# A change to a kernel

A Trainium2 kernel in raw Bass. Each change is traced through the code before it is run; then its result is given, and at the end why.

## The inputs

The reference program's inputs, by name, type and shape:

~~~text
x: float32 [6250, 256]
src: int32 [100000]
dst: int32 [100000]
edge_attr_128: float32 [100000, 128]
edge_attr_32: float32 [100000, 32]
edge_weight: float32 [100000]
L0_gnn_Wq: float32 [256, 256]
L0_gnn_bq: float32 [256]
L0_gnn_Wk: float32 [256, 256]
L0_gnn_bk: float32 [256]
L0_gnn_Wv: float32 [256, 256]
L0_gnn_bv: float32 [256]
L0_gnn_Wo: float32 [256, 256]
L0_gnn_bo: float32 [256]
L0_gnn_W1: float32 [256, 512]
L0_gnn_b1: float32 [512]
L0_gnn_W2: float32 [512, 256]
L0_gnn_b2: float32 [256]
L0_gnn_bn1_g: float32 [256]
L0_gnn_bn1_b: float32 [256]
L0_gnn_bn2_g: float32 [256]
L0_gnn_bn2_b: float32 [256]
L1_gnn_W_n2m: float32 [128, 256]
L1_gnn_b_n2m: float32 [128]
L1_gnn_W_r2m: float32 [128, 32]
L1_gnn_b_r2m: float32 [128]
L1_gnn_W_lin1: float32 [128, 128]
L1_gnn_W_lin2: float32 [128, 128]
L1_gnn_b_lin2: float32 [128]
L1_gnn_W_m2n: float32 [256, 128]
L2_gnn_Wn: float32 [256, 256]
L2_gnn_bn: float32 [256]
L2_gnn_We: float32 [256, 128]
L2_gnn_be: float32 [256]
L2_gnn_attn: float32 [1, 1, 256]
L3_gnn_W: float32 [256, 256]
L3_gnn_b: float32 [256]
~~~

## The kernel

This version passes the check below. Parts that the changes do not touch are left out, as marked.

~~~python
from contextlib import ExitStack
import numpy as np
import concourse.bass as bass
from concourse import mybir
F32 = mybir.dt.float32
BF16 = mybir.dt.bfloat16
I32 = mybir.dt.int32
ALU = mybir.AluOpType
ACT = mybir.ActivationFunctionType
AX_X = mybir.AxisListType.X
DVE_ENGINE = mybir.EngineType.DVE
PE_ENGINE = mybir.EngineType.PE
# ... lines 13 to 15 left out
P = 128
N_NODES, N_EDGES = 6250, 100000
D = 256
HEADS, HEAD_DIM = 8, 32
# ... lines 20 to 22 left out
NB = -(-N_NODES // P)
# ... lines 24 to 28 left out
G = 8
RING = 4
# ... lines 31 to 50 left out
ROW0 = D + HEADS
ACC_W = D + 2 * HEADS + 1
ROW2 = D + 2
CHUNK = 448
# ... lines 55 to 61 stand in the diff
    at, end = {}, 0
    for name, w in widths:
        at[name] = (end, end + w)
        end += w
# ... lines 66 to 89 left out
def inside(n):
    return not isinstance(n, int) or n < BATCHES
def later(n, than=0):
    return not isinstance(n, int) or n > than
# ... lines 94 to 103 left out
def build(nc, inp, out):
    top = ExitStack()
    with top:
        carriers = nc.alloc_semaphore("carriers")
        held = []
        def sem(name):
            held.append(nc.alloc_semaphore(name))
            return held[-1]
# ... lines 112 to 115 left out
        def sb(stack, name, shape, dt=F32):
            return stack.enter_context(nc.sbuf_tensor(name, shape, dt))
# ... lines 118 to 125 left out
        banks = top.enter_context(nc.psum_tensor("banks", [P, 8, 512], F32))
        const = sb(top, "const", [P, CONST_W])
        cols = sb(top, "cols", [P, COLS_W])
        X = sb(top, "X", [P, NB, D])
# ... lines 130 to 148 left out
        scores = sb(top, "scores", [P, NB, HEADS])
        reach = sb(top, "reach", [G * HEADS, BATCHES, 2, G])
# ... lines 151 to 166 left out
        qkv_w, qkv_w_in = sb(first, "qkv_w", [P, 6 * D]), sem("qkv_w_in")
# ... lines 168 to 176 left out
        coef_steps, coef_root = sem("coef_steps"), sem("coef_root")
        restart_out, where_out = sem("restart_out"), sem("where_out")
        def coef_sums(dve, first, end, done):
# ... lines 180 to 183 left out
            v.tensor_tensor(diff, even_mean, odd_mean, ALU.subtract)
# ... lines 185 to 199 left out
        st = ExitStack()
        with st:
# ... lines 202 to 204 left out
            before = sb(st, "before", [P, GROUPS, NB + 1])
# ... lines 206 to 221 left out
            prep_in, const_in, cols_in, dst_in, src_in, x_in, bias_in = (sem(n) for n in (
                "prep_in", "const_in", "cols_in", "dst_in", "src_in", "x_in", "bias_in"))
            dst_parts, src_parts = sem("dst_parts"), sem("src_parts")
            tiles_placed, lasts_free, firsts_spread = sem("tiles_placed"), sem("lasts_free"), sem("firsts_spread")
            idx_dve = sem("idx_dve")
            picked, counted, placed = sem("picked"), sem("counted"), sem("placed")
            changes, ends_spread, src_kept = sem("changes"), sem("ends_spread"), sem("src_kept")
            where_turned, where_ready = sem("where_turned"), sem("where_ready")
            restart_ready = sem("restart_ready")
            with nc.Block() as blk:
# ... lines 232 to 234 left out
                def _(dve):
# ... lines 236 to 257 left out
                    def split(to, of, loaded, parts):
# ... lines 259 to 263 left out
                        v.tensor_tensor(end_parts[:, to, 1, :, :], end_f[:, to, :, :], end_parts[:, to, 0, :, :], ALU.subtract).then_inc(parts, 1)
# ... lines 265 to 418 left out
        def first_node_stage():
            st = ExitStack()
            with st:
# ... lines 422 to 429 left out
                wgt_in, cut_steps, sine_done = sem("n0_wgt_in"), sem("n0_cut_steps"), sem("n0_sine_done")
                (bias_in, cleared, row_taken, chain, rest_stats, h_ready, turned, hT_ready, product, row_ready, reach_steps) = (sem(f"n0_{n}") for n in (
                    "bias_in", "cleared", "row_taken", "chain", "rest_stats", "h_ready", "turned", "hT_ready", "product", "row_ready", "reach_steps"))
                row_free = [sem(f"n0_stored{u}") for u in range(ROWS_OUT)]
                with nc.Block() as blk:
# ... lines 435 to 448 left out
                    def _(pool):
# ... lines 450 to 452 left out
                        def keep_scores(b, u, _):
                            nc.gpsimd.tensor_copy(acc[:, bass.ds(b, 1), :].squeeze(1), nothing[:, :])
                            pool.wait_ge(row_ready, ready(b))
                            nc.gpsimd.tensor_copy(scores[:, bass.ds(b, 1), :].squeeze(1), row[:, u, D:ROW0]).then_inc(row_taken, 1)
                        each(ROWS_OUT, pool, NB, keep_scores)
                    @blk.scalar
                    def _(act):
                        act.sem_inc(h_ready, 2)
                        act.sem_inc(hT_ready, 2)
                        def normed(b):
# ... lines 463 to 465 left out
                            nc.scalar.activation(h[:, b % 2, :], X[:, b, :], ACT.Relu, bias=nbias[:, b:b + 1], scale=rstd[:, b:b + 1]).then_inc(h_ready, 1)
                        normed(0)
                        for b in range(NB):
                            if b == EARLY - 2:
                                coef_roots(act, EARLY, NB, COEF_STEPS)
                            if b == 40:
                                act.wait_ge(cut_steps, 4)
                                nc.scalar.activation(wgt[:, :, :], turn[:, :, :], ACT.Sin, scale=float(np.pi)).then_inc(sine_done, 1)
# ... lines 474 to 477 left out
                            nc.scalar.copy(hT[:, b % 2, :, :], banks[:, b % 2, 0:D].rearrange("p (f n) -> p f n", f=2)).then_inc(hT_ready, 1)
# ... lines 479 to 503 left out
                    def _(dve):
                        v = nc.vector
                        dve.sem_inc(row_ready, 2)
                        def row_of(b):
# ... lines 508 to 517 left out
                            v.tensor_reduce(row[:, u, D:ROW0], qk[:, w, 0:D].rearrange("p (h c) -> p h c", h=HEADS), AX_X, ALU.add).then_inc(row_ready, 1)
                        GH = G * HEADS
# ... lines 520 to 528 left out
                        def own_keys(d, line, first):
                            dve.wait_ge(reach_steps, 2)
                            v.tensor_tensor(near[0:GH, d, :, :], by_batch(line, first)[0:GH], of_tile, ALU.mult).then_inc(reach_steps, 1)
                        def sum_own_keys(d):
                            dve.wait_ge(reach_steps, 4 + d)
                            v.tensor_reduce(own_key[0:GH, d, :], near[0:GH, d, :, :], AX_X, ALU.add).then_inc(reach_steps, 1)
                        def other_keys(d, line, first):
                            dve.wait_ge(reach_steps, 6)
                            v.tensor_tensor(near[0:GH, d, :, :], by_batch(line, first)[0:GH],
                                            own_key[0:GH, d, :].unsqueeze(2).broadcast_to([GH, BATCHES, G]), ALU.not_equal).then_inc(reach_steps, 1)
# ... lines 539 to 547 left out
                        def whole_turns():
                            dve.wait_ge(cut_steps, 2)
                            v.tensor_scalar(wgt[:, :, :], wgt[:, :, :], ROUNDER, None, ALU.subtract).then_inc(cut_steps, 1)
                        def parts_of_turns():
                            dve.wait_ge(cut_steps, 3)
                            v.tensor_tensor(turn[:, :, :], turn[:, :, :], wgt[:, :, :], ALU.subtract).then_inc(cut_steps, 1)
# ... lines 554 to 562 left out
                        def cutoff_rest(c):
                            dve.wait_ge(cut_steps, 7 + 2 * c)
                            v.tensor_tensor(cut[:, :, :], cut[:, :, :], cut_parts[:, c, :, :], ALU.subtract).then_inc(cut_steps, 1)
# ... lines 566 to 628 left out
        def load_blocks(engine, n):
            return nc.values_load_multi_w_load_instructions(
                batch_row[0:1, bass.ds(n, 1), 0:G].squeeze(1), engines=[engine], min_val=0, max_val=NB - 1,
                skip_runtime_bounds_check_because="clamped when they were made")[1]
        class RowAhead:
# ... lines 634 to 636 left out
            def read(self, n):
                if not inside(n):
                    return
                self.blocks = nc.values_load_multi_w_load_instructions(
                    batch_row[0:1, bass.ds(n, 1), 0:self.count].squeeze(1), engines=[DVE_ENGINE], min_val=0, max_val=NB - 1,
# ... lines 642 to 650 left out
        def of_node(ap, b):
            return ap[:, bass.ds(b, 1), :].squeeze(1)
# ... lines 653 to 660 left out
        def add_tile(dve, j, q, block, summed_tile, added, width, turn=4):
            dve.wait_ge(summed_tile, summed(j, q))
            dve.wait_ge(added, j * G + q + 4)
            at = acc[:, bass.ds(block, 1), 0:width].squeeze(1)
            nc.vector.tensor_tensor(at, at, banks[:, 2 + q % turn, 0:width], ALU.add).then_inc(added, 1)
        def softmax_edges(tag, table, row_w, sum_w, heads, node_work=None):
            many = heads > 1
            slope = ATT0_SLOPE if many else ATT2_SLOPE
            GH = G * heads
            ring_w = max(row_w, sum_w)
            st = ExitStack()
            with st:
# ... lines 673 to 675 left out
                restart = sb(st, f"{tag}_restart", [GH, 2, FLAGS], BF16)
                maxes = sb(st, f"{tag}_maxes", [GH, P])
                tops = sb(st, f"{tag}_tops", [GH, NEIGHBOURS])
                carry = sb(st, f"{tag}_carry", [GH, 2])
                val = sb(st, f"{tag}_val", [P, GH])
                sums = sb(st, f"{tag}_sums", [P, 3, GH])
                leaky = sb(st, f"{tag}_leaky", [P, RING, 3, GH])
                power = sb(st, f"{tag}_power", [P, 2, GH])
# ... lines 684 to 691 stand in the diff
                else:
                    weight = sb(st, f"{tag}_weight", [P, RING, G])
                    weighted_hot = sb(st, f"{tag}_weighted_hot", [P, 2, G, P])
                node = node_work(st) if node_work else None
                gathered = [sem(f"{tag}_gathered{u}") for u in range(RING)]
                restart_in = [sem(f"{tag}_restart_in{u}") for u in range(2)]
                (apart_ready, hot_ready, val_ready, val_turned, scan_fwd, scan_ready, max_turned, leaky_ready, power_ready, ends_ready, exp_ready,
                 tops_ready, tops_spread, carry_ready, scan_on_ready, weighted, delta_ready, scale_ready, scaled, summed_tile, added, logit_ready) = (sem(f"{tag}_{n}") for n in (
                     "apart_ready", "hot_ready", "val_ready", "val_turned", "scan_fwd", "scan_ready", "max_turned", "leaky_ready",
                     "power_ready", "ends_ready", "exp_ready", "tops_ready", "tops_spread", "carry_ready", "scan_on_ready", "weighted", "delta_ready", "scale_ready", "scaled", "summed_tile", "added", "logit_ready"))
# ... lines 702 to 708 stand in the diff
                spread_psum = banks[:, 0, P:P + NEIGHBOURS]
                carry_psum = spread_psum[0:GH, :]
                max_psum = banks[:, 0, MAX_AT:MAX_AT + GH]
                leads = ident[0:GH, :] if many else const_("lead")[0:G * HEADS, :]
                same_head = const_("same_head")[0:GH, :] if many else ones[0:GH, :]
                of_last = const_(f"of_tile{heads}")[0:GH, G - 1:G]
                top_of_tile = const_(f"tops{heads}")[0:GH, :].rearrange("p (d c) -> p d c", d=2)
                with nc.Block() as blk:
                    @blk.gpsimd
                    def _(pool):
                        gather_batches(pool, table, row_w, rows, gathered, summed_tile, cutoff_picked if many else None)
                    @blk.sync
                    def _(sp):
# ... lines 722 to 731 left out
                        def batch(j, r, k=None, last=None):
                            if many:
                                if inside(j + 2):
                                    load_rows(j + 2, r % 2)
                                load(j, r % 2)
                            elif inside(j + 2):
# ... lines 738 to 757 left out
                    def _(act):
                        if many:
                            act.sem_inc(apartT_ready, 2)
                        def one_hot(n, u):
                            if later(n):
                                act.wait_ge(hot_ready, n)
                            for q in range(G):
                                last = nc.scalar.activation(apart[:, q, :], iota_n, ACT.Abs, bias=dst_loc[:, bass.ds(n * G + q, 1)], scale=-1.0)
                            last.then_inc(apart_ready, 1)
                            act.wait_ge(apart_ready, n + 1)
                            nc.scalar.activation(hot[:, u, :, :], apart[:, :, :], ACT.Relu, bias=ones[:, 0:1], scale=-1.0).then_inc(hot_ready, 1)
                        def one_hotT(n, w):
                            act.wait_ge(node_rows_ready[w], (n - w) * 8 + 16)
                            if later(n):
                                act.wait_ge(hotT_ready, n)
                            nc.scalar.activation(apartT[:, :, :], node_rows_in[:, w, :, :], ACT.Abs, bias=const_("minus_p")).then_inc(apartT_ready, 1)
                            act.wait_ge(apartT_ready, ready(n))
# ... lines 775 to 780 stand in the diff
                            nc.scalar.activation(sums[:, 1, :], at_dst[:, :], ACT.Copy, scale=2.0).then_inc(own_ready, 1)
                        def exponent(n, u):
                            act.wait_ge(power_ready, n + 1)
                            if many:
                                to = rows[:, u, :, D:D + 2 * HEADS].rearrange("p t (c h) -> p c t h", c=2)
                                nc.scalar.activation(to, power[:, :, :].rearrange("p c (t h) -> p c t h", t=G), ACT.Exp)
                                if later(n):
                                    act.wait_ge(weighted, 2 * n)
                                nc.scalar.activation(banks[:, 1, 0:GH], power[:, 0, :], ACT.Exp).then_inc(exp_ready, 1)
                            else:
# ... lines 791 to 794 left out
                                for q in range(G):
                                    nc.scalar.activation(weighted_hot[:, u % 2, q, :], hot[:, u, q, :], ACT.Copy, scale=weight[:, u, q:q + 1]).then_inc(weighted, 1)
                            if many:
                                act.wait_ge(leaky_ready, n + 2)
                                nc.scalar.activation(ends[:, u, 0, :], leaky[:, u, 2, 0:heads], ACT.Copy, scale=same_first[:, bass.ds(n, 1)])
                                nc.scalar.activation(ends[:, u, 1, :], leaky[:, (u - 1) % RING, 2, GH - heads:GH], ACT.Copy,
                                                     scale=same_last[:, bass.ds(n, 1)]).then_inc(ends_ready, 1)
                        def rescaling(n):
                            act.wait_ge(delta_ready, n + 1)
                            if later(n):
                                act.wait_ge(scaled, n)
                            nc.scalar.activation(scale_to[:, :], banks[:, 6, 0:heads], ACT.Exp).then_inc(scale_ready, 1)
                        for n in range(3):
                            one_hot(n, n)
                        act.wait_ge(hot_ready, 3)
# ... lines 810 to 818 stand in the diff
                            even = r % 2 == 0
                            if many and inside(j + 1):
                                own_logit(j + 1)
                            if inside(j + 3):
# ... lines 823 to 825 left out
                            if even and last is not None:
                                node.act_norm(act, last, load_ranked(ACT_ENGINE, last))
                            if not even and last is not None:
# ... lines 829 to 834 stand in the diff
                                node.act_keep(act, last)
                            if inside(j + 1):
                                rescaling(j + 1)
# ... lines 838 to 850 left out
                            node.act_own(act, end, b_end)
                    @blk.tensor
                    def _(pe):
                        pe.sem_inc(summed_tile, RING * G)
                        def dst_side(n, blocks, first, end):
# ... lines 856 to 868 stand in the diff
                            pe.wait_ge(val_ready, n + 1)
                            pe.sem_inc(carriers, 1)
                            nc.tensor.transpose(scan_psum, val[:, :], ident).then_inc(val_turned, 1)
                        def spread_tops(n):
                            pe.wait_ge(tops_ready, 2 * n + 2)
                            nc.tensor.matmul(spread_psum, leads, reach[:, bass.ds(n, 1), :, :].squeeze(1).rearrange("p d c -> p (d c)"), start=True, stop=False)
                            nc.tensor.matmul(spread_psum, same_head, tops[:, :], start=False, stop=True).then_inc(tops_spread, 1)
                        def turn_max(n):
                            pe.wait_ge(scan_ready, ready(n))
                            pe.sem_inc(carriers, 1)
                            nc.tensor.transpose(max_psum, maxes[:, :], ident[0:GH, 0:GH]).then_inc(max_turned, 1)
                        def delta(n, u):
                            pe.wait_ge(hot_ready, n + 1)
                            pe.wait_ge(ends_ready, n + 1)
                            if later(n):
# ... lines 884 to 914 left out
                        def batch(j, r, k=None, last=None):
                            u, un = r, (r + 1) % RING
                            more, still = inside(j + 1), inside(j + 2)
                            blocks = load_blocks(PE_ENGINE, j + 2) if many and still else None
# ... lines 919 to 925 left out
                            if many and still:
                                dst_side(j + 2, blocks, 0, 3)
# ... lines 928 to 931 left out
                            if many and still:
                                dst_side(j + 2, blocks, 3, G)
                            sums_of(j, u, 5)
                            sums_of(j, u, 6)
                            if still:
# ... lines 937 to 952 left out
                    def _(dve):
# ... lines 954 to 957 left out
                        v.memset(leaky[:, :, :, :], 0.0)
                        v.memset(hot[:, RING - 1, :, :], 0.0)
                        if many:
# ... lines 961 to 980 stand in the diff
                                dve.wait_ge(logit_ready, n + 1)
                                v.tensor_tensor(val[:, :].rearrange("p (t h) -> p t h", t=G), rows[:, u, :, D:ROW0],
                                                at_dst[:, :].rearrange("p (t h) -> p t h", t=G), ALU.max).then_inc(val_ready, 1)
                            else:
                                v.tensor_tensor(sums[:, 0, :].unsqueeze(2), rows[:, u, :, D + 1:D + 2], edge_q[:, bass.ds(n * G, G)].unsqueeze(2), ALU.add).then_inc(logit_ready, 1)
                                dve.wait_ge(logit_ready, n + 1)
                                v.scalar_tensor_tensor(val[:, :], sums[:, 0, :], slope, sums[:, 0, :], ALU.mult, ALU.max).then_inc(val_ready, 1)
                        def scan_tiles(n, w):
                            dve.wait_ge(val_turned, n + 1)
# ... lines 990 to 995 left out
                        def tile_tops(n):
                            dve.wait_ge(scan_on_ready, n + 1)
                            ends_of = maxes[:, 0:P:P - 1][:, ::-1].unsqueeze(2).broadcast_to([GH, 2, G - 1])
                            v.tensor_tensor(tops[:, 1:NEIGHBOURS - 1].rearrange("p (d c) -> p d c", d=2), top_of_tile, ends_of, ALU.mult).then_inc(tops_ready, 1)
                        def carries(n):
                            dve.wait_ge(tops_spread, n + 1)
                            v.tensor_reduce(carry[:, :], carry_psum.rearrange("p (d c) -> p d c", d=2), AX_X, ALU.max).then_inc(carry_ready, 1)
# ... lines 1003 to 1007 left out
                            v.scalar_tensor_tensor(maxes[:, :], restart[:, w, 2 * P:3 * P], carry[:, 1:2], maxes[:, :], ALU.add, ALU.max).then_inc(scan_ready, 1)
                        def keep_top(n):
                            dve.wait_ge(scan_ready, ready(n))
                            v.tensor_scalar(tops[:, 0:1], maxes[:, P - 1:P], of_last, None, ALU.mult).then_inc(tops_ready, 1)
                        top_of = max_psum
                        def logit(n, u):
                            dve.wait_ge(logit_ready, n + 1)
                            v.tensor_tensor(sums[:, 0, :].rearrange("p (t h) -> p t h", t=G), rows[:, u, :, D:ROW0],
                                            at_dst[:, :].rearrange("p (t h) -> p t h", t=G), ALU.add)
                        def take_max(n, u):
                            dve.wait_ge(max_turned, n + 1)
                            if many:
                                v.tensor_tensor(sums[:, 2, :], top_of, at_dst[:, :], ALU.add).then_inc(sums_ready, 1)
                            else:
                                if later(n):
                                    dve.wait_ge(exp_ready, n)
                                v.tensor_tensor(power[:, 0, :], val[:, :], top_of, ALU.subtract).then_inc(power_ready, 1)
                                v.tensor_copy(leaky[:, u, 2, :], top_of).then_inc(leaky_ready, 1)
                        def leak(n, u):
                            dve.wait_ge(sums_ready, n + 1)
                            dve.wait_ge(own_ready, n + 1)
                            v.scalar_tensor_tensor(leaky[:, u, :, :], sums[:, :, :], slope, sums[:, :, :], ALU.mult, ALU.max).then_inc(leaky_ready, 1)
                        def powers(n, u):
                            dve.wait_ge(leaky_ready, n + 2)
                            if many:
                                v.tensor_tensor(power[:, :, :], leaky[:, u, 0:2, :], leaky[:, u, 2, :].unsqueeze(1).broadcast_to([P, 2, GH]),
                                                ALU.subtract).then_inc(power_ready, 1)
                                return
                            v.tensor_scalar(ends[:, u, 0, :], leaky[:, u, 2, 0:1], same_first[:, bass.ds(n, 1)], None, ALU.mult)
                            v.tensor_scalar(ends[:, u, 1, :], leaky[:, (u - 1) % RING, 2, GH - 1:GH], same_last[:, bass.ds(n, 1)], None, ALU.mult).then_inc(ends_ready, 1)
                        def weigh(n, u, half):
                            dve.wait_ge(exp_ready, n + 1)
                            to = rows[:, u, half * G // 2:(half + 1) * G // 2, 0:D].rearrange("p t (h c) -> p t h c", h=HEADS)
                            e = banks[:, 1, half * GH // 2:(half + 1) * GH // 2].rearrange("p (t h) -> p t h", t=G // 2)
                            v.tensor_tensor(to, to, e.unsqueeze(3).broadcast_to([P, G // 2, HEADS, HEAD_DIM]), ALU.mult).then_inc(weighted, 1)
                        def rescale(j, block):
                            dve.wait_ge(scale_ready, j + 1)
                            dve.wait_ge(added, j * G + 4)
                            if many:
                                num = acc[:, bass.ds(block, 1), 0:D].squeeze(1).rearrange("p (h c) -> p h c", h=HEADS)
                                den = acc[:, bass.ds(block, 1), D:D + 2 * HEADS].squeeze(1).rearrange("p (c h) -> p c h", c=2)
                                v.tensor_tensor(num, num, scale_to[:, :].unsqueeze(2).broadcast_to([P, HEADS, HEAD_DIM]), ALU.mult)
                                v.tensor_tensor(den, den, scale_to[:, :].unsqueeze(1).broadcast_to([P, 2, HEADS]), ALU.mult).then_inc(scaled, 1)
                            else:
                                at = acc[:, bass.ds(block, 1), 0:sum_w].squeeze(1)
# ... lines 1053 to 1057 left out
                            tile_tops(n)
                        def all_maxima(n, w):
                            carries(n)
                            join_first(n, w)
# ... lines 1062 to 1072 stand in the diff
                        if many:
                            logit(0, 0)
                        take_max(0, 0)
# ... lines 1076 to 1083 stand in the diff
                            weigh(0, 0, 1)
                        tile_maxima(1, 1)
                        def batch(j, r, k=None, last=None):
                            u, un = r, (r + 1) % RING
                            more, still = inside(j + 1), inside(j + 2)
                            blocks = ahead.blocks
                            even = r % 2 == 0
                            if not many:
                                b, b_last = blocks[G], blocks[G + 1]
                            def add(q):
                                add_tile(dve, j, q, blocks[q], summed_tile, added, sum_w)
                            rescale(j, blocks[0])
# ... lines 1096 to 1113 left out
                                if many:
                                    leak(j + 1, un)
                            if k is not None and not even:
                                node.dve_aggregate(dve, k)
# ... lines 1118 to 1135 stand in the diff
                            if many and more:
                                weigh(j + 1, un, 1)
                            ahead.read(j + 1)
                            if k is not None and not even:
                                node.dve_refine(dve, k, 1)
                            add(7)
                            if still:
# ... lines 1143 to 1165 left out
        def plain_edges(tag, table, width, filtered, node_work):
            st = ExitStack()
            with st:
# ... lines 1169 to 1179 left out
                gathered = [sem(f"{tag}_gathered{u}") for u in range(RING)]
                hot_ready, summed_tile, added, columns_ready = (sem(f"{tag}_{n}") for n in ("hot_ready", "summed_tile", "added", "columns_ready"))
                if filtered:
                    edge_ready = [sem(f"{tag}_edge_in{u}") for u in range(RING)]
                    (scaled_ready, turned, scaledT_ready, filters, filtered_rows, logits, products, w_in, attn_ready,
                     we_attn_psum, we_attn_ready) = (sem(f"{tag}_{n}") for n in (
# ... lines 1186 to 1192 left out
                with nc.Block() as blk:
# ... lines 1194 to 1221 left out
                    def _(act):
                        if filtered:
                            act.sem_inc(scaledT_ready, 1)
                        def keep_scaledT(n, w):
                            act.wait_ge(turned, n + 1)
                            act.wait_ge(filters, free(n))
                            nc.scalar.copy(scaledT[:, w, :, :], banks[0:3 * (RADIAL + 1), 6, 0:3 * P].rearrange("p (g e) -> p g e", g=3)).then_inc(scaledT_ready, 1)
                        def scale_radial(n, u, w):
                            act.wait_ge(edge_ready[u], arrived(n, u))
                            if later(n, 1):
                                act.wait_ge(turned, n - 1)
                            act.sem_inc(carriers, 1)
                            nc.scalar.copy(scaled[:, w, :, RADIAL:].squeeze(2), cutoff[:, bass.ds(n * G, G)])
                            for q in range(G):
                                last = nc.scalar.activation(scaled[:, w, q, 0:RADIAL], edge_in[:, u, q, EDGE_DIM:], ACT.Copy, scale=cutoff[:, bass.ds(n * G + q, 1)])
# ... lines 1237 to 1244 left out
                        def batch(j, r, k=None, last=None):
                            if filtered and inside(j + 2):
# ... lines 1247 to 1352 left out
                    def _(dve):
# ... lines 1354 to 1383 left out
                        def edge_logits(n):
                            dve.wait_ge(products, n + 1)
                            v.tensor_reduce(edge_q[:, bass.ds(n * G, G)], logit_part[:, :, :], AX_X, ALU.add).then_inc(logits, 1)
# ... lines 1387 to 1394 left out
                        def batch(j, u, k=None, last=None):
                            un, u2 = (u + 1) % RING, (u + 2) % RING
                            blocks = ahead.blocks
# ... lines 1398 to 1478 left out
        def layer0_tail():
            st = ExitStack()
            with st:
# ... lines 1482 to 1487 left out
                weights_in = [sem(f"{name}_in") for name in ("wo", "w1", "w2", "w_n2m")]
# ... lines 1489 to 1491 left out
        def attention_out(RT, part, whole, scaling, weights, weights_in):
            st = ExitStack()
            with st:
# ... lines 1495 to 1503 left out
                steps, root = sem("ao_steps"), sem("ao_root")
                values_in = [sem(f"ao_values_in{u}") for u in range(2)]
                own_part, with_sum, att_ready, turned, attT_ready, h_ready, product, kept = (sem(f"ao_{n}") for n in (
                    "own_part", "with_sum", "att_ready", "turned", "attT_ready", "h_ready", "product", "kept"))
                bn_steps, bn_root = sem("ao_bn_steps"), sem("ao_bn_root")
                DEG_STEP = 2
                with nc.Block() as blk:
# ... lines 1511 to 1519 left out
                    def _(act):
# ... lines 1521 to 1527 left out
                        def prepare(b, u):
                            act.wait_ge(product, free(b))
                            nc.scalar.activation(h[:, u, :], X[:, bass.ds(b, 1), :].squeeze(1), ACT.Relu,
                                                 bias=nbias[:, bass.ds(b, 1)], scale=rstd[:, bass.ds(b, 1)]).then_inc(h_ready, 1)
                            act.wait_ge(turned, ready(b))
                            nc.scalar.copy(attT[:, u, :, :], banks[:, u, 0:D].rearrange("p (f n) -> p f n", f=2)).then_inc(attT_ready, 1)
# ... lines 1534 to 1569 left out
                    def _(dve):
# ... lines 1571 to 1598 left out
                        def block(b, u, more):
                            dve.wait_ge(own_part, ready(b))
                            v.tensor_tensor(att_sum[:, u, :], att_sum[:, u, :], acc[:, bass.ds(b, 1), 0:D].squeeze(1), ALU.add).then_inc(with_sum, 1)
# ... lines 1602 to 1613 left out
        def feed_forward(RT, part, whole, scaling, weights, weights_in):
            st = ExitStack()
            with st:
                w1, w2 = weights
                hidden = sb(st, "hidden", [P, 2, 4, CHUNK])
                normed, up, hidden_ready, down, merged = (sem(f"ff_{n}") for n in ("normed", "up", "hidden_ready", "down", "merged"))
                bn_steps, bn_root = sem("ff_bn_steps"), sem("ff_bn_root")
# ... lines 1621 to 1683 left out
        def add_and_filter(RT, scaling, w, w_in):
            st = ExitStack()
            with st:
# ... lines 1687 to 1692 left out
                bias_spread, folded, w12_ready = (sem(f"af_{n}") for n in ("bias_spread", "folded", "w12_ready"))
                (normed, turned, updated, steps, mean_ready, var_ready, root, h_ready, h_turned, hT_ready, product, row_ready) = (sem(f"af_{n}") for n in (
                    "normed", "turned", "updated", "steps", "mean_ready", "var_ready", "root", "h_ready", "h_turned", "hT_ready", "product", "row_ready"))
                row_free = [sem(f"af_stored{u}") for u in range(ROWS_OUT)]
# ... lines 1697 to 1699 left out
                with nc.Block() as blk:
# ... lines 1701 to 1708 left out
                    def _(act):
# ... lines 1710 to 1720 left out
                        def keep(b):
# ... lines 1722 to 1724 left out
                            nc.scalar.copy(hT[:, b % 2, :, :], banks[:, 2 + b % 2, 0:D].rearrange("p (f n) -> p f n", f=2)).then_inc(hT_ready, 1)
# ... lines 1726 to 1731 left out
                        nc.scalar.copy(w12[:, :, :], banks[:, 6, 0:3 * FILTERS].rearrange("p (f c) -> p f c", f=3)).then_inc(w12_ready, 1)
# ... lines 1733 to 1831 left out
        class GcnNode:
            def __init__(self, st):
                self.updated, self.out_done, self.part_ready, self.bias_ready = (sem(f"gc_{n}") for n in ("updated", "out_done", "part_ready", "bias_ready"))
# ... lines 1835 to 1847 left out
            def sp_store(self, sp, k):
# ... lines 1849 to 1852 left out
                sp.dma_start(out[bass.ds(b * P, LAST), :], X[0:LAST, bass.ds(b, 1), :].squeeze(1)).then_inc(self.out_done, 16)
                sp.dma_start(out[bass.ds(c * P + LAST, P - LAST), :], X[LAST:P, bass.ds(c, 1), :].squeeze(1)).then_inc(self.out_done, 16)
            def sp_end(self, sp):
                sp.wait_ge(self.out_done, 32 * NB + 32)
        class GatNode:
            def __init__(self, st):
# ... lines 1859 to 1866 left out
                (self.w_in, self.den, self.share_ready, self.part_ready, self.updated, self.steps, self.coefs, self.h_ready, self.turned, self.hT_ready,
                 self.product, self.row_ready, self.own_kept, self.stored) = (sem(f"gn_{n}") for n in (
# ... lines 1869 to 1881 left out
            def dve_share(self, dve, k, b, added, j):
                dve.wait_ge(added, j * G + 4)
                nc.vector.tensor_scalar(self.share[:, 0:1], acc[:, bass.ds(b, 1), D:D + 1].squeeze(1), 1e-16, None, ALU.add).then_inc(self.den, 1)
                dve.wait_ge(self.den, k + 1)
                nc.vector.reciprocal(self.share[:, 1:2], self.share[:, 0:1]).then_inc(self.share_ready, 1)
            def act_part(self, act, k, b):
# ... lines 1888 to 1890 left out
                nc.scalar.activation(banks[:, 7, 0:D], acc[:, bass.ds(b, 1), 0:D].squeeze(1), ACT.Relu, scale=self.share[:, 1:2]).then_inc(self.part_ready, 1)
# ... lines 1892 to 1925 left out
            def act_norm(self, act, k, b):
# ... lines 1927 to 1929 left out
                nc.scalar.activation(self.h[:, :], of_node(X, b), ACT.Relu, bias=self.norm[:, 7:8], scale=self.norm[:, 6:7]).then_inc(self.h_ready, 1)
# ... lines 1931 to 1937 left out
            def act_keep(self, act, k):
                act.wait_ge(self.turned, k + 2)
                act.sem_inc(carriers, 1)
                nc.scalar.copy(self.hT[:, :, :], banks[:, 1, 0:D].rearrange("p (f n) -> p f n", f=2)).then_inc(self.hT_ready, 1)
# ... lines 1942 to 1952 left out
            def act_own(self, act, k, b):
                act.wait_ge(self.row_ready, k + 2)
                act.sem_inc(carriers, 1)
                nc.scalar.copy(acc[:, bass.ds(b, 1), 0:D].squeeze(1), self.row[:, :]).then_inc(self.own_kept, 1)
# ... lines 1957 to 1963 left out
        class FilterNode:
            def __init__(self, st, scratch):
# ... lines 1966 to 1977 left out
                (self.w_in, self.w2_ready, self.agg_ready, self.turned, self.aggT_ready, self.lin_psum, self.lin_ready, self.to_node, self.updated,
                 self.steps, self.root, self.coefs, self.h_ready, self.h_turned, self.hT_ready, self.product, self.row_ready, self.stored, self.cleared) = (
                     sem(f"fn_{n}") for n in (
# ... lines 1981 to 2009 left out
            def act_take(self, act, k, b, added, j):
# ... lines 2011 to 2013 left out
                nc.scalar.copy(self.agg[:, :], at).then_inc(self.agg_ready, 1)
                act.wait_ge(self.agg_ready, k + 1)
                act.sem_inc(carriers, 1)
                nc.scalar.activation(at, self.agg[:, :], ACT.Copy, scale=0.0).then_inc(self.cleared, 1)
# ... lines 2018 to 2022 left out
            def act_keep_sums(self, act, k):
                act.wait_ge(self.turned, k + 1)
                act.sem_inc(carriers, 1)
                nc.scalar.copy(self.aggT[:, :], banks[:, 7, 0:P]).then_inc(self.aggT_ready, 1)
# ... lines 2027 to 2060 left out
            def act_norm(self, act, k, b):
# ... lines 2062 to 2064 left out
                nc.scalar.activation(self.h[:, :], of_node(X, b), ACT.Relu, bias=self.norm[:, 4:5], scale=self.norm[:, 3:4]).then_inc(self.h_ready, 1)
# ... lines 2066 to 2071 left out
            def act_keep(self, act, k):
                act.wait_ge(self.h_turned, k + 2)
                act.sem_inc(carriers, 1)
                nc.scalar.copy(self.hT[:, :, :], banks[:, 7, 0:D].rearrange("p (f n) -> p f n", f=2)).then_inc(self.hT_ready, 1)
# ... lines 2076 to 2138 left out
    def padded(array, rows, value=0):
# ... lines 2140 to 2183 left out
~~~

## The check

Each version is built for the chip and then run in the instruction-level simulator with its race detector on. The run must end, and the outputs must be finite and agree with the reference within bounds. A version can fail by a data race, a semaphore race, a deadlock, NaN or inf, wrong values, a read of memory that it has not written, or a refusal by the build. The simulator fills memory that was never written with NaN and refuses most reads of bytes that still belong to an earlier tile.

## Change 1, to the kernel above

~~~diff
--- before.py
+++ after.py
@@ -55,7 +55,6 @@
 CHUNKS = N_PAD // CHUNK
 SET = 2 * CHUNK // P
 NEIGHBOURS = 2 * G
-PART_W = 3 * HEADS
 MAX_AT = P + 2 * NEIGHBOURS
 FLAGS = 3 * P
 def columns(*widths):
@@ -684,8 +683,7 @@
                 scale_to = sb(st, f"{tag}_scale_to", [P, heads])
                 ends = sb(st, f"{tag}_ends", [P, RING, 2, heads])
                 if many:
-                    hotT = sb(st, f"{tag}_hotT", [P, G, P], BF16)
-                    score_parts = sb(st, f"{tag}_score_parts", [P, NB, PART_W], BF16)
+                    hotT = sb(st, f"{tag}_hotT", [P, G, P])
                     node_rows_in = sb(st, f"{tag}_node_rows", [P, 2, G, P], BF16)
                     apartT = sb(st, f"{tag}_apartT", [P, G, P], BF16)
                     at_dst = sb(st, f"{tag}_at_dst", [P, GH])
@@ -702,7 +700,6 @@
                 if many:
                     apartT_ready, hotT_ready, dst_scores, sums_ready, own_ready = (sem(f"{tag}_{n}") for n in (
                         "apartT_ready", "hotT_ready", "dst_scores", "sums_ready", "own_ready"))
-                    split_steps, parts_ready = sem(f"{tag}_split_steps"), sem(f"{tag}_parts_ready")
                     cutoff_picked, cutoff_kept = sem(f"{tag}_cutoff_picked"), sem(f"{tag}_cutoff_kept")
                     node_rows_ready = [sem(f"{tag}_node_rows_in{u}") for u in range(2)]
                 scan_psum = banks[0:GH, 0, 0:P]
@@ -775,6 +772,11 @@
                             if later(n):
                                 act.wait_ge(dst_scores, n)
                             nc.scalar.activation(hotT[:, :, :], apartT[:, :, :], ACT.Relu, bias=ones[:, 0:1], scale=-1.0).then_inc(hotT_ready, 1)
+                        def keep_dst(n):
+                            act.wait_ge(dst_scores, n + 1)
+                            if later(n):
+                                act.wait_ge(sums_ready, n)
+                            nc.scalar.copy(at_dst[:, :], banks[:, 7, 0:GH]).then_inc(logit_ready, 1)
                         def own_logit(n):
                             act.wait_ge(logit_ready, n + 1)
                             act.wait_ge(leaky_ready, n + 1)
@@ -810,9 +812,11 @@
                         if many:
                             one_hotT(0, 0)
                             one_hotT(1, 1)
+                            keep_dst(0)
                             own_logit(0)
                         exponent(0, 0)
                         if many:
+                            keep_dst(1)
                             one_hotT(2, 0)
                         rescaling(0)
                         def batch(j, r, k=None, last=None):
@@ -829,6 +833,8 @@
                                 node.act_own(act, last, load_ranked(ACT_ENGINE, last))
                             if inside(j + 1):
                                 exponent(j + 1, (r + 1) % RING)
+                            if many and inside(j + 2):
+                                keep_dst(j + 2)
                             if many and inside(j + 3):
                                 one_hotT(j + 3, (r + 3) % 2)
                             if even and last is not None:
@@ -856,13 +862,11 @@
                             if first == 0:
                                 if later(n):
                                     pe.wait_ge(logit_ready, n)
-                                if isinstance(n, int) and n == 0:
-                                    pe.wait_ge(parts_ready, 1)
                                 pe.wait_ge(hotT_ready, n + 1)
                                 pe.sem_inc(carriers, 1)
                             for q in range(first, end):
-                                last = nc.tensor.matmul(banks[:, 7, q * PART_W:(q + 1) * PART_W], hotT[:, q, :],
-                                                        score_parts[:, bass.ds(blocks[q], 1), :].squeeze(1), start=True, stop=True)
+                                last = nc.tensor.matmul(banks[:, 7, q * HEADS:(q + 1) * HEADS], hotT[:, q, :],
+                                                        scores[:, bass.ds(blocks[q], 1), :].squeeze(1), start=True, stop=True)
                             if end == G:
                                 last.then_inc(dst_scores, 1)
                         def turn_val(n):
@@ -961,20 +965,6 @@
                             v.memset(rows[:, 0:RING - 2, :, ACC_W - 1:ACC_W], 1.0)
                         v.memset(ends[:, :, :, :], 0.0).then_inc(leaky_ready, 1)
                         dve.wait_ge(leaky_ready, 1)
-                        def split_scores():
-                            part = [score_parts[:, :, c:PART_W:3] for c in range(3)]
-                            v.tensor_copy(part[0], scores[:, :, :]).then_inc(split_steps, 1)
-                            dve.wait_ge(split_steps, 1)
-                            v.tensor_tensor(scores[:, :, :], scores[:, :, :], part[0], ALU.subtract).then_inc(split_steps, 1)
-                            dve.wait_ge(split_steps, 2)
-                            v.tensor_copy(part[1], scores[:, :, :]).then_inc(split_steps, 1)
-                            dve.wait_ge(split_steps, 3)
-                            v.tensor_tensor(scores[:, :, :], scores[:, :, :], part[1], ALU.subtract).then_inc(split_steps, 1)
-                            dve.wait_ge(split_steps, 4)
-                            v.tensor_copy(part[2], scores[:, :, :]).then_inc(parts_ready, 1)
-                        def keep_dst(n):
-                            dve.wait_ge(dst_scores, n + 1)
-                            v.tensor_reduce(at_dst[:, :], banks[:, 7, 0:G * PART_W].rearrange("p (g c) -> p g c", c=3), AX_X, ALU.add).then_inc(logit_ready, 1)
                         def value(n, u):
                             dve.wait_ge(gathered[u], arrived(n, u))
                             if many:
@@ -1062,11 +1052,9 @@
                             join_last(n, w)
                             keep_top(n)
                         if many:
-                            split_scores()
                             dve.wait_ge(cutoff_picked, 1)
                             v.tensor_copy(cutoff[:, :].rearrange("p (h k) -> p h k", h=2), banks[:, 2:4, 0:HALF]).then_inc(cutoff_kept, 1)
                             v.memset(rows[:, RING - 2:RING, :, ACC_W - 1:ACC_W], 1.0)
-                            keep_dst(0)
                         value(0, 0)
                         tile_maxima(0, 0)
                         all_maxima(0, 0)
@@ -1076,8 +1064,6 @@
                         if many:
                             leak(0, 0)
                         powers(0, 0)
-                        if many:
-                            keep_dst(1)
                         value(1, 1)
                         if many:
                             weigh(0, 0, 0)
@@ -1118,18 +1104,18 @@
                             add(3)
                             if more:
                                 powers(j + 1, un)
-                            if many and still:
-                                keep_dst(j + 2)
                             if k is not None and not even:
                                 node.dve_guess(dve, k)
                             add(4)
-                            if still:
+                            if not many and still:
                                 value(j + 2, (r + 2) % RING)
                             if last is not None and not even:
                                 node.dve_row(dve, last, b_last)
                             add(5)
                             if k is not None and not even:
                                 node.dve_refine(dve, k, 0)
+                            if many and still:
+                                value(j + 2, (r + 2) % RING)
                             if many and more:
                                 weigh(j + 1, un, 0)
                             add(6)
~~~

### Trace

1. The hunks in order:
   - `PART_W` is removed.
   - `hotT` goes from BF16 to F32 `[P, G, P]`; `score_parts` is removed.
   - Semaphores `split_steps` and `parts_ready` are removed.
   - A ScalarE `keep_dst` is added: bank 7, columns 0:GH, into `at_dst`; it waits on `dst_scores` and `sums_ready` and increments `logit_ready`.
   - ACT prologue: `keep_dst(0)` before `own_logit(0)`, `keep_dst(1)` after `exponent(0, 0)`.
   - ACT batch: `keep_dst(j + 2)` between `exponent(j + 1)` and `one_hotT(j + 3)`.
   - PE `dst_side`: wait on `parts_ready` gone; 8-column outputs; moving operand is `scores`.
   - DVE: `split_scores` and its `keep_dst` removed, with their calls in prologue and batch.
   - DVE batch: for `many`, `value(j + 2)` moves from after `add(4)` to after `add(5)`.

2. Space. `hotT` grows by 8·128·2 = 2048 bytes per partition. `score_parts` was 49·24·2 = 2352 bytes. The total falls by 304 bytes.

3. Operands of the new matmul. `hotT[:, q, :]` is F32, 128 by 128. `scores[:, bass.ds(blocks[q], 1), :].squeeze(1)` is F32 by the default of `sb`, 128 by 8. Both sides have one dtype. Outputs are `q * 8:(q + 1) * 8`, so q = 7 ends at column 64 = GH, 256 bytes of one 2 KiB bank. Each matmul has `start=True, stop=True`; a start clears only written-bits, not data, as the Trainium skill's PSUM page states, so eight complete groups at disjoint columns keep their values.

4. Values. `apartT` holds |node row − p|, and Relu(1 − apartT) is 0 or 1, now in F32. The old code summed three BF16 parts of a score; the new one picks the F32 score through a one-hot column. `banks[:, 7, 0:GH]` is laid out (t, h), which is how `value` views `at_dst`: `"p (t h) -> p t h", t=G`. The layout agrees with the old reduction over c=3.

5. Who writes `scores` under that name? `keep_scores` on GpSimd copies `row[:, u, D:ROW0]` into block b of `scores` for all b through `each(ROWS_OUT, pool, NB, keep_scores)`, in an earlier block. The old `split_scores` read the same tensor as its first act, in a block opened in the same place, with no wait of its own on `row_taken`. What the block boundary emits is not printed, but PE now begins after the same boundary. The removed wait `parts_ready` guarded only `score_parts`. The subtractions that overwrote `scores` are removed as well, so no DVE write races the PE read.

6. Is bank 7 safe? PE writes batch n after `pe.wait_ge(logit_ready, n)`, so the ScalarE copy of batch n − 1 has completed. The copy waits `dst_scores >= n + 1`, incremented on the last matmul (q = 7), and matmuls complete in program order. For n = 0 there is no previous reader. Other printed bank users of the `many` path are 0, 1, 2 to 5 and 6. The bank 7 uses in `GatNode` and `FilterNode` belong to node work of other stages. No collision shows.

7. `at_dst` read after write. `value(n)` and `logit(n)` wait `logit_ready >= n + 1`; `own_logit(n)` waits the same on ScalarE. `take_max(n)` follows `value(n)` on DVE through the chain val_ready, val_turned, scan, max_turned. The increment is attached to the copy itself, so it marks completion. `logit_ready` in the `many` case had only DVE `keep_dst` as source and now has only ScalarE `keep_dst`; the `value` increment is in the `else` branch. The counts stay 1 per batch.

8. `at_dst` write after read, the new cross-engine hazard. Can `keep_dst(n)` overwrite while batch n − 1 is being read? Its wait is `sums_ready >= n`, the increment of `take_max(n - 1)`. Numbers: `keep_dst(1)` needs 1, from `take_max(0, 0)`; `keep_dst(7)` needs 7, from `take_max(6)`. `value(n - 1)` is finished by its semaphore chain. `logit(n - 1)` carries no increment but stands before `take_max(n - 1)` in the prologue; `leak` needs both with only `sums_ready`, so the batch must keep that order. The Trainium skill's PSUM page calls the VectorE queue strict FIFO, and its vector page says the next op does not start until the pipe empties absent the overlap cases; the reads of `logit` thus precede completion of `take_max`. The last reader, `own_logit(n - 1)`, is on ScalarE ahead of `keep_dst(n)`: in batch j, `own_logit(j + 1)` precedes `keep_dst(j + 2)`. Also `exponent(j + 1)` between them waits `power_ready`, which follows `leak` waiting `own_ready`, so that read has completed too. Closed.

9. Prologue for deadlock. ACT `one_hotT(0, 0)` runs; PE `dst_side(0)` needs `hotT_ready` 1 and gives `dst_scores` 1. `one_hotT(1, 1)` needs 1. `keep_dst(0)` gives `logit_ready` 1. `own_logit(0)` needs `leaky_ready` 1, from the memset. DVE goes value(0), maxima, logit, take_max, leak, powers. `exponent(0, 0)` follows `power_ready` 1; its ends part needs `leaky_ready` 2, from `leak(0)`. `keep_dst(1)` needs `dst_scores` 2: PE `dst_side(1)` needs `logit_ready` 1 and `hotT_ready` 2, both met. DVE `value(1, 1)` then needs `logit_ready` 2 and nothing earlier on ACT depends on it. `one_hotT(2, 0)` needs `dst_scores` 2. `rescaling(0)` comes after. PE prologue lines are left out; a `turn_val(1)` before `delta(0)` would still be served, since `keep_dst(1)` precedes `rescaling(0)`.

10. Middle batch j = 5. ACT: own_logit(6), one_hot(8), exponent(6), `keep_dst(7)` needing `dst_scores` 8 and `sums_ready` 7, then `one_hotT(8)` needing `dst_scores` 8. PE `dst_side(7)` needs `logit_ready` 7 (keep_dst(6), batch 4) and `hotT_ready` 8 (one_hotT(7), batch 4). DVE `take_max(6)` precedes `powers(6)`, so `exponent(6)` already implies `sums_ready` 7. DVE `value(7)` after `add(5)` waits `logit_ready` 8. PE reaches `sums_of(j, 5)` and `sums_of(j, 6)` before the later `if still:` work, so `add(5)` never waits for `value(7)`. If `turn_val(7)` stands there, `value(7)` comes before `add(6)` and `add(7)`, so PE's next sum is not needed first. `weigh(6, 0)` waits `exp_ready` 7, from `exponent(6)` ahead of `keep_dst(7)`. `delta(6)` does not need `dst_side(7)`: its `ends_ready` 7 comes in `exponent(6)`, ahead of `keep_dst(7)`. No cycle.

11. Ends. For j = BATCHES − 2, `inside(j + 2)` is false, so `keep_dst`, `dst_side` and `value` all stop together; `keep_dst` ran BATCHES times. `value` for one head keeps its old place, so the one-head path is unchanged.

12. `val` and `rows` under the moved `value`: it writes `val` later than before on the same DVE queue, behind the same earlier waits, and `tile_maxima` after `add(7)` still follows it. The write `hotT` by ScalarE waits `dst_scores >= n`, so PE has finished reading the single buffer.

13. Weighing. No fault was found. The riskiest access is the ScalarE overwrite of the single `at_dst` while DVE may read it; `act.wait_ge(sums_ready, n)` closes it, and the read of `own_logit(n - 1)` is covered by the `power_ready` wait of `exponent(n - 1)`, which follows `leak` waiting `own_ready`. Remaining doubt lies in omitted PE and DVE lines. The forecast is that the version passes.

Verdict before the run: it passes the check (chance of passing: 88 in 100).

### Result

The version passed the check.

## Why change 1 passed

A near version failed with a data race:

~~~text
PsumBankConflict: PSUM bank conflict (core 0): Activation READ(banks) and the earlier DVE READ(banks) both use PSUM bank 7, partitions 0-31, and nothing orders them: the earlier instruction is DVE instruction #350 and engine Activation is only synchronized with DVE instructions through #347.
Prior Instruction I-20249 : DVE TensorTensor wait:S[e0_dst_scores]>=1 out=[dt.float32@e0_val_set:[[64, 128], [1, 64]]] in=[dt.float32@edge_rows_set+256:[[8736, 128], [273, 8], [1, 8]], dt.float32@banks_set+3584:[[4096, 128], [1, 64]]] op=AluOpType.max  update:S[e0_val_ready]++1
[cut]
~~~

From that version to this one (the hunks that bear on the fault; 4 others are left out):

~~~diff
--- before.py
+++ after.py
@@ -687,4 +687,5 @@
                     node_rows_in = sb(st, f"{tag}_node_rows", [P, 2, G, P], BF16)
                     apartT = sb(st, f"{tag}_apartT", [P, G, P], BF16)
+                    at_dst = sb(st, f"{tag}_at_dst", [P, GH])
                 else:
                     weight = sb(st, f"{tag}_weight", [P, RING, G])
@@ -706,6 +707,4 @@
                 carry_psum = spread_psum[0:GH, :]
                 max_psum = banks[:, 0, MAX_AT:MAX_AT + GH]
-                def at_dst(n):
-                    return banks[:, 7, n % 2 * GH:(n % 2 + 1) * GH]
                 leads = ident[0:GH, :] if many else const_("lead")[0:G * HEADS, :]
                 same_head = const_("same_head")[0:GH, :] if many else ones[0:GH, :]
@@ -774,8 +773,13 @@
                                 act.wait_ge(dst_scores, n)
                             nc.scalar.activation(hotT[:, :, :], apartT[:, :, :], ACT.Relu, bias=ones[:, 0:1], scale=-1.0).then_inc(hotT_ready, 1)
+                        def keep_dst(n):
+                            act.wait_ge(dst_scores, n + 1)
+                            if later(n):
+                                act.wait_ge(sums_ready, n)
+                            nc.scalar.copy(at_dst[:, :], banks[:, 7, 0:GH]).then_inc(logit_ready, 1)
                         def own_logit(n):
-                            act.wait_ge(dst_scores, n + 1)
+                            act.wait_ge(logit_ready, n + 1)
                             act.wait_ge(leaky_ready, n + 1)
-                            nc.scalar.activation(sums[:, 1, :], at_dst(n), ACT.Copy, scale=2.0).then_inc(own_ready, 1)
+                            nc.scalar.activation(sums[:, 1, :], at_dst[:, :], ACT.Copy, scale=2.0).then_inc(own_ready, 1)
                         def exponent(n, u):
                             act.wait_ge(power_ready, n + 1)
@@ -853,11 +861,10 @@
                         def dst_side(n, blocks, first, end):
                             if first == 0:
-                                if n >= 2:
-                                    pe.wait_ge(sums_ready, n - 1)
-                                    pe.wait_ge(own_ready, n - 1)
+                                if later(n):
+                                    pe.wait_ge(logit_ready, n)
                                 pe.wait_ge(hotT_ready, n + 1)
                                 pe.sem_inc(carriers, 1)
                             for q in range(first, end):
-                                last = nc.tensor.matmul(at_dst(n)[:, q * HEADS:(q + 1) * HEADS], hotT[:, q, :],
+                                last = nc.tensor.matmul(banks[:, 7, q * HEADS:(q + 1) * HEADS], hotT[:, q, :],
                                                         scores[:, bass.ds(blocks[q], 1), :].squeeze(1), start=True, stop=True)
                             if end == G:
@@ -962,7 +969,7 @@
                             dve.wait_ge(gathered[u], arrived(n, u))
                             if many:
-                                dve.wait_ge(dst_scores, n + 1)
+                                dve.wait_ge(logit_ready, n + 1)
                                 v.tensor_tensor(val[:, :].rearrange("p (t h) -> p t h", t=G), rows[:, u, :, D:ROW0],
-                                                at_dst(n).rearrange("p (t h) -> p t h", t=G), ALU.max).then_inc(val_ready, 1)
+                                                at_dst[:, :].rearrange("p (t h) -> p t h", t=G), ALU.max).then_inc(val_ready, 1)
                             else:
                                 v.tensor_tensor(sums[:, 0, :].unsqueeze(2), rows[:, u, :, D + 1:D + 2], edge_q[:, bass.ds(n * G, G)].unsqueeze(2), ALU.add).then_inc(logit_ready, 1)
@@ -995,12 +1002,11 @@
                         top_of = max_psum
                         def logit(n, u):
-                            dve.wait_ge(dst_scores, n + 1)
+                            dve.wait_ge(logit_ready, n + 1)
                             v.tensor_tensor(sums[:, 0, :].rearrange("p (t h) -> p t h", t=G), rows[:, u, :, D:ROW0],
-                                            at_dst(n).rearrange("p (t h) -> p t h", t=G), ALU.add)
+                                            at_dst[:, :].rearrange("p (t h) -> p t h", t=G), ALU.add)
                         def take_max(n, u):
                             dve.wait_ge(max_turned, n + 1)
                             if many:
-                                dve.wait_ge(own_ready, n + 1)
-                                v.scalar_tensor_tensor(sums[:, 2, :], sums[:, 1, :], 0.5, top_of, ALU.mult, ALU.add).then_inc(sums_ready, 1)
+                                v.tensor_tensor(sums[:, 2, :], top_of, at_dst[:, :], ALU.add).then_inc(sums_ready, 1)
                             else:
                                 if later(n):
~~~

The rule comes from the message and the Trainium skill's PSUM page: two engines may not touch one bank × quadrant unordered, even as two readers. The easiest place to break it is bank 7, since both ScalarE (`own_logit`) and VectorE (`value`, `logit`, `take_max`) need the destination scores.

In the near version both read `at_dst(n)` straight from bank 7. `own_logit(n)` and `value(n)` each waited on `dst_scores` and neither waited for the other. The printed prior read is `value` for batch 0: `op=AluOpType.max`, `e0_dst_scores` at 1, offset 3584 = 7 × 512. The Activation instruction is cut; it is likely `own_logit(0)`.

Here the only printed reader of bank 7 for these scores is `nc.scalar.copy(at_dst[:, :], banks[:, 7, 0:GH])`. VectorE and `own_logit` wait on `logit_ready` and read the SBUF copy. PE stays apart both ways: the copy waits `dst_scores >= n + 1`, and `dst_side(n)` waits `logit_ready >= n`.

The single `at_dst` is reused safely. `act.wait_ge(sums_ready, n)` follows `take_max(n - 1)`, the last VectorE reader, while `own_logit(n - 1)` stands earlier on ScalarE. `exponent(n - 1)` lies between them and, through `powers` and `leak`, implies `own_ready`.

The trace in hindsight. The forecast was right. Steps 6, 7 and 8 decided it: PE and ScalarE ordered on bank 7, VectorE reading the SBUF copy, and the copy's reuse guarded by `sums_ready`. The final step ranked the `at_dst` overwrite as riskiest and never tested the ScalarE and VectorE read pair on bank 7 that broke the near version, though steps 6 and 7 hold the facts that exclude it.

Left-out lines carried step 6 on which stage the `GatNode` and `FilterNode` uses of bank 7 belong to, parts of steps 9 and 10 on PE order, and step 12 on `tile_maxima` after `add(7)`. The pass settles in the simulator that these cause no conflict or deadlock; the chip was not run.

To carry over. When the consumer of a PSUM result moves between VectorE and ScalarE, list every engine that reads or writes that bank and find a wait for each pair, two reads included; then check that the SBUF copy is not overwritten before its last reader on either engine.
